# A change to a kernel

A Trainium2 kernel in raw Bass. Each change is traced through the code before it is run; then its result is given, and at the end why.

## The inputs

From the reference program:

~~~python
kernel_name = 'mk_gnn_preln_d4_gnn_r16_f4b2e1'
~~~

The reference program's inputs, by name, type and shape:

~~~text
x: float32 [6250, 128]
src: int32 [200000]
dst: int32 [200000]
edge_attr_16: float32 [200000, 16]
edge_type_8: int32 [200000]
L0_gnn_W_l: float32 [128, 128]
L0_gnn_b_l: float32 [128]
L0_gnn_W_r: float32 [128, 128]
L1_gnn_coeff: float32 [8, 2]
L1_gnn_W: float32 [3, 128, 128]
L1_gnn_h_bias: float32 [128]
L1_gnn_loop_weight: float32 [128, 128]
L2_gnn_Wq: float32 [128, 128]
L2_gnn_bq: float32 [128]
L2_gnn_Wk: float32 [128, 128]
L2_gnn_bk: float32 [128]
L2_gnn_Wv: float32 [128, 128]
L2_gnn_bv: float32 [128]
L2_gnn_We: float32 [16, 128]
L2_gnn_Wskip: float32 [128, 128]
L2_gnn_bskip: float32 [128]
L2_gnn_Wbeta: float32 [384, 1]
~~~

## The kernel

This version passes the check below. Parts that the changes do not touch are left out, as marked.

~~~python
import concourse.bass as bass
from concourse import mybir
from concourse.alu_op_type import AluOpType as ALU
from contextlib import ExitStack
F32 = mybir.dt.float32
I32 = mybir.dt.int32
U16 = mybir.dt.uint16
BF16 = mybir.dt.bfloat16
F16 = mybir.dt.float16
ACT = mybir.ActivationFunctionType
AX = mybir.AxisListType
ENGINE = mybir.EngineType
P = 128
N, D, E = 6250, 128, 200000
NB = -(-N // P)
# ... lines 16 to 22 left out
G = 8
TILES = -(-(E // P + NB) // (2 * G)) * 2 * G
GROUPS = TILES // G
ITERS = GROUPS // 2
WD, CS = 4, 2 + ED
WS = CS + 1
# ... lines 29 to 31 left out
K = 16
GC = 4
DEALS = EC // GC
GB = 4
RING = 4
TRASH = RING * P
CT = P // K
SPANS = -(-TILES // P)
CHUNKS = SPANS * CT
NOWHERE = DEALS * P
LIFT = 1 << 14
LOW = 64
BINS = 64
ATTR = 17
LB = 7
GAP = 256
CODE = 512
T16 = 16
LN_EPS = 1e-5
BINS_AHEAD = 4
BLOCKS = -(-DEALS // GB)
PADDED = BLOCKS * GB + 4
class Chain:
    def __init__(self, eng, sem):
        self.eng, self.sem, self.n = eng, sem, 0
    def link(self, ins):
        ins.then_inc(self.sem, 1)
        self.n += 1
        self.eng.wait_ge(self.sem, self.n)
def wide(stat, rows=NB):
    return stat.unsqueeze(2).to_broadcast([P, rows, D])
def part_of(r):
    return slice(r * LB, (r + 1) * LB)
def norm_moments(nc, chain, moments, stat, src, r, var_ready):
    here = part_of(r)
    for b in range(r * LB, (r + 1) * LB):
        last = nc.vector.bn_stats(moments[:, b, :], src[:, b, :])
# ... lines 69 to 81 left out
        last = nc.vector.tensor_scalar(tmp[:, b, :], src[:, b, :], stat[:, 0, b:b + 1], stat[:, 1, b:b + 1], ALU.subtract, ALU.mult)
# ... lines 83 to 89 left out
def norm_store(sp, table, h, ready, stored):
    rows = table.rearrange("(r b p) d -> r p b d", b=LB, p=P)
    for r in range(NB // LB):
        sp.wait_ge(ready, r + 1)
        sp.dma_start(rows[r], h[:, r * LB:(r + 1) * LB, :]).then_inc(stored, 16)
# ... lines 95 to 101 left out
def blocks_of(nc, engine, table, first, count, below=NB):
    _, values = nc.values_load_multi_w_load_instructions(
        table[0:1, bass.ds(first, count)], engines=(engine,), min_val=0, max_val=below - 1,
        skip_runtime_bounds_check_because="the sort writes block numbers below NB, and tiles below TILES")
    return values
def build(nc, x_in, src_in, dst_in, ea_in, et_in, wl_in, bl_in, wr_in, coeff_in, w1_in, hb_in, loop_in,
          wq_in, bq_in, wk_in, bk_in, wv_in, bv_in, we_in, wskip_in, bskip_in, wbeta_in, out):
    h_tab = nc.dram_tensor("h_tab", (NB * P, D), F32).ap()
    kv_tab = nc.dram_tensor("kv_tab", (NB * P, 2 * D), F32).ap()
    dealt_dst = nc.dram_tensor("dealt_dst", (TRASH * K + TILES * P, WD), BF16).ap()
    staged = nc.dram_tensor("staged", (NOWHERE + P, K * WS), I32).ap()
    by_src = nc.dram_tensor("by_src", (TILES * P, WS), I32).ap()
    by_dst = dealt_dst[TRASH * K:, :]
    with ExitStack() as keep:
        first_done = keep.enter_context(nc.semaphore("first_done"))
        sent_dst, sent_src = ([keep.enter_context(nc.semaphore(f"sent_{name}{r}")) for r in range(RING)] for name in ("dst", "src"))
        def sb(name, shape, dt=F32, where=keep):
            return where.enter_context(nc.sbuf_tensor(name, list(shape), dt))
# ... lines 120 to 130 left out
        before = sb("before", [P, P], F16)
        blk_dst = sb("blk_dst", [1, TILES], I32)
        blk_src = sb("blk_src", [1, TILES], I32)
        ends_src = sb("ends_src", [1, NB], I32)
        code = sb("guard_code", [P, NB, 1])
        rep_row = sb("guard_row", [P, NB, 1], I32)
        rep = sb("guard_edge", [P, NB, WS], I32)
# ... lines 138 to 140 left out
        with ExitStack() as edges:
            ranks_src = ranks_of("src", edges)
            words_src = sb("words_src", [P, EC, 2], F32, edges)
            chunk_row = sb("chunk_row", [P, CHUNKS], I32, edges)
            with ExitStack() as others:
# ... lines 146 to 149 left out
                owner = sb("owner", [BINS, TILES], F16, others)
                chunk_no = sb("chunk_no", [P, CHUNKS], F32, others)
                done_with = rank_phase(nc, x_in, src_in, dst_in, et_in, x, h, tmp, moments, stat, ident, place, minus, before, lane, blk_dst, blk_src,
                                       ends_src, eps, trash, ranks_dst, ranks_src, words_dst, words_src, h_tab, by_dst, staged, first_done,
# ... lines 154 to 162 left out
        with ExitStack() as sums1:
# ... lines 164 to 167 left out
            scan = [flat[:, n * TILES:(n + 1) * TILES].unsqueeze(2) for n in range(3)]
# ... lines 169 to 182 left out
def rank_phase(nc, x_in, src_in, dst_in, et_in, x, h, tmp, moments, stat, ident, place, minus, before, lane,
               blk_dst, blk_src, ends_src, eps, trash, ranks_dst, ranks_src, words_dst, words_src, h_tab, by_dst, staged, first_done,
               shift, ends, rises, owner, chunk_no):
    with ExitStack() as own:
        sb = lambda name, shape, dt=F32: own.enter_context(nc.sbuf_tensor(name, list(shape), dt))
        done_with = []
        def sem(name):
            done_with.append(own.enter_context(nc.semaphore(name)))
            return done_with[-1]
        chunk_dst, slot_dst, chunk_src, slot_src = ranks_dst[0], ranks_dst[1], ranks_src[0], ranks_src[1]
        src_i = sb("src_i", [P, EC], I32)
        dst_i, et_i = chunk_src[:].bitcast(I32), slot_src[:].bitcast(I32)
        bin_dst, bin_src = sb("bin_dst", [P, EC], BF16), sb("bin_src", [P, EC], BF16)
        after_zero = h[:].rearrange("p b d -> p (b d)")[:, TILES * WD // 2:]
# ... lines 197 to 200 left out
        int_a, int_b = (room[:, k * EC:(k + 1) * EC].bitcast(I32) for k in (2, 3))
# ... lines 202 to 211 left out
        tint = sb("tint", [BINS, 3], I32)
        upto = sb("upto", [BINS, DEALS + 1], I32)
        whole = sb("whole", [BINS, DEALS + 1])
        more = sb("more", [BINS, DEALS])
        back = sb("back", [BINS, DEALS])
        away = [sb(f"away{n}", [BINS, DEALS], I32) for n in range(3)]
        lane_bits = sb("lane_bits", [P, 2], I32)
        tile_no = sb("tile_no", [BINS, TILES], F16)
        lists = sb("lists", [BINS, DEALS + 1])
        stages = sb("stages", [BINS, DEALS + 1])
        rest = sb("rest", [BINS, 1])
        beyond = sb("beyond", [BINS, 1])
        line, rise = sb("line", [BINS, DEALS + 1]), sb("rise", [BINS, DEALS + 1], I32)
        high = sb("high", [BINS, DEALS + 1], I32)
        reached = sb("reached", [BINS, TILES], BF16)
        real = sb("real", [BINS, 1], BF16)
        zeros16 = sb("zeros16", [P, CQ], F16)
        first_idx, first_row = sb("first_idx", [P, 1], I32), sb("first_row", [P, D])
        banks = [own.enter_context(nc.psum_tensor(f"sort_ps{s}", [P, 4, 512], F32)) for s in range(2)]
        zero = h[:].rearrange("p b d -> p (b d)")[:, 0:TILES * WD // 2].bitcast(I32)
        x_loaded, idx_loaded, et_loaded, zeroed = sem("x_loaded"), sem("idx_loaded"), sem("et_loaded"), sem("zeroed")
        consts, built, zero_ready, x_padded = sem("consts"), sem("const_chain"), sem("zero_ready"), sem("x_padded")
        steps = sem("sort_steps")
        oh_ready = [sem(f"onehot_ready{s}") for s in range(2)]
        oh_used = [sem(f"onehot_used{s}") for s in range(2)]
        slot_used = [sem(f"slot_used{s}") for s in range(2)]
        mask_ready, mask_used, start_ready = sem("mask_ready"), sem("mask_used"), sem("start_ready")
        start_row_ready = [sem(f"start_row_ready{t}") for t in range(BINS_AHEAD)]
        row_bins_ready, row_sel_ready, row_found = sem("row_bins_ready"), sem("row_sel_ready"), sem("row_found")
        cnt_ready, tiles_ready, base_ready = sem("cnt_ready"), sem("tiles_ready"), sem("base_ready")
        more_ready, first_ready, firsts_read = sem("more_ready"), sem("first_ready"), sem("firsts_read")
        reached_ready, blk_ready, blk_used = sem("reached_ready"), sem("blk_ready"), sem("blk_used")
        var_ready, root_ready, h_ready, h_stored = sem("var0"), sem("root0"), sem("h0_ready"), sem("h0_stored")
        centred = sem("centred0")
        ZD, ZS = TILES * WD, K * WS
        ZEROS = 16 * 2
        SERVED = (-(-NB // 2), NB // 2)
        with nc.Block() as block:
            @block.sync
            def _(sp):
# ... lines 252 to 255 left out
                sp.dma_start(x[:, 0:NB - 1, :], x_in[0:(NB - 1) * P, :].rearrange("(b p) d -> p b d", p=P)).then_inc(x_loaded, 16)
                sp.dma_start(x[0:NT, NB - 1, :], x_in[(NB - 1) * P:N, :]).then_inc(x_loaded, 16)
# ... lines 258 to 271 left out
            def _(pool):
# ... lines 273 to 278 left out
                for table, size, base in ((place, P, 1), (minus, P, -1), (bins, BINS, 0), (tile_no, TILES, 0)):
                    ch.link(nc.gpsimd.iota(table[:], pattern=[[1 if base >= 0 else -1, size]], base=base, channel_multiplier=0,
# ... lines 281 to 287 left out
                keep_where(rest[:], ALU.not_equal, float(TILES), -NB, [[0, 1]])
# ... lines 289 to 291 left out
                for table, value in ((last_row, 1.0), (last_lift, K - 1.0)):
                    ch.link(nc.gpsimd.memset(table[:], 0.0))
                    ch.link(nc.gpsimd.memset(table[0:NB, P - 1:P], value))
# ... lines 295 to 297 left out
                ch.link(nc.gpsimd.memset(lower[:], 1.0))
                keep_where(lower[:], ALU.is_gt, 0.0, 0, [[1, BINS]], -1)
                ch.link(nc.gpsimd.memset(twice[:], 0.0))
                ch.link(nc.gpsimd.memset(twice[:, BINS:BINS + 1], 1.0))
                ch.link(nc.gpsimd.memset(real[:], 1.0))
                keep_where(real[:], ALU.is_ge, 0.0, -1, [[0, 1]])
                keep_where(real[:], ALU.is_ge, 0.0, NB - 1, [[0, 1]], -1)
                ch.link(nc.gpsimd.memset(eps[:], LN_EPS))
                ch.link(nc.gpsimd.memset(lane_bits[:], 0))
                for half in range(2):
                    ch.link(nc.gpsimd.iota(lane_bits[64 * half:64 * half + 64, half:half + 1], pattern=[[0, 1]],
                                           base=63 << 23, channel_multiplier=1 << 24))
                nc.gpsimd.memset(zeros16[:], 0.0).then_inc(consts, 1)
                ch.link(nc.gpsimd.memset(first_idx[:], 0))
                pool.indirect_dma_start(first_row[:], None, x_in, bass.IndirectOffsetOnAxis(ap=first_idx[:], axis=0)).then_inc(first_done, 16)
                pool.wait_ge(first_done, 16)
            @block.scalar
            def _(act):
                for r in range(NB // LB):
                    norm_root(nc, act, stat, eps, r, var_ready, root_ready)
                    if r:
                        norm_relu(nc, act, h, tmp, r - 1, centred, h_ready)
                norm_relu(nc, act, h, tmp, NB // LB - 1, centred, h_ready)
            @block.vector
            def _(dve):
                ch = Chain(dve, steps)
                nc.vector.memset(x[:, NB - 1, :], 0.0).then_inc(x_padded, 1)
                nc.vector.memset(zero, 0).then_inc(zero_ready, 1)
                for t in (dst_i, src_i, et_i):
                    ch.link(for_pads(lambda r, c: nc.vector.memset(t[r, c], 0)))
# ... lines 328 to 352 left out
                def rank(turn, bins_of, ranks, blk):
                    chunk, slot, first, opened = ranks
# ... lines 355 to 383 left out
                    by_group = lambda table: table.rearrange("p (g c) -> p g c", c=GC)
# ... lines 385 to 394 left out
                    nc.vector.memset(first[:, DEALS:], 0.0)
                    nc.vector.tensor_scalar(first[:, 0:DEALS], filled, 1.0, None, ALU.add)
# ... lines 397 to 400 left out
                    nc.vector.tensor_copy(blk[:].rearrange("p (c q) -> p c q", c=4), banks[1][0:1, :, 0:TILES // 4]).then_inc(blk_used, 1)
# ... lines 402 to 451 left out
            def _(pe):
                pe.wait_ge(consts, 1)
                for turn in range(2):
# ... lines 455 to 475 left out
                    for c in range(4):
                        last = nc.tensor.matmul(banks[1][0:1, c, 0:TILES // 4], real[:], reached[:, c * (TILES // 4):(c + 1) * (TILES // 4)],
# ... lines 478 to 503 left out
def tiles_of(table, count):
    return table.rearrange("(g j p) w -> g p j w", j=count, p=P)
def one_hot(nc, dve_out, place, places, tiles):
    return nc.vector.tensor_tensor(dve_out, place.unsqueeze(1).to_broadcast([P, tiles, P]),
                                   places.to_broadcast([P, tiles, P]), ALU.is_equal)
def sum_phase(nc, tag, acc, place, blk, sorted_edges, table):
    H, AHEAD, SUMS = G // 2, 2, 3
    Q16 = T16 // H
    QUADS = TILES // H
    with ExitStack() as own:
        sb = lambda name, shape, dt=F32: own.enter_context(nc.sbuf_tensor(f"{tag}_{name}", list(shape), dt))
        sem = lambda name: own.enter_context(nc.semaphore(f"{tag}_{name}"))
        words = [sb(f"words{b}", [P, T16, 3], I32) for b in range(3)]
        rows = [sb(f"rows{b}", [P, H, D]) for b in range(RING)]
        onehot = [sb(f"onehot{b}", [P, H, P]) for b in range(RING)]
        sums = [own.enter_context(nc.psum_tensor(f"{tag}_sums{b}", [P, H, GAP], F32)) for b in range(SUMS)]
        iota = own.enter_context(nc.psum_tensor(f"{tag}_iota", [P, P], F32))
        laid = sem("laid")
        words_ready = [sem(f"words_ready{b}") for b in range(3)]
        rows_ready = [sem(f"rows_ready{b}") for b in range(RING)]
        oh_ready, summed, added, cleared = sem("onehot_ready"), sem("pair_summed"), sem("added"), sem("cleared")
        pairs_of = lambda q: 2 * (q + 1)
        with nc.Block() as block:
            @block.sync
            def _(sp):
                blocks = tiles_of(sorted_edges, T16)
                for k in range(TILES // T16):
                    if k >= 3:
                        sp.wait_ge(summed, pairs_of((k - 2) * Q16 - 1))
                    sp.dma_start(words[k % 3][:], blocks[k][:, :, 0:3]).then_inc(words_ready[k % 3], 16)
            @block.gpsimd
            def _(pool):
                for q in range(QUADS):
                    b = q % RING
                    if q >= RING:
                        pool.wait_ge(summed, pairs_of(q - RING))
                    k, at = q // Q16, q % Q16 * H
                    if at == 0:
                        pool.wait_ge(words_ready[k % 3], 16 * (k // 3 + 1))
                    pool.nop(nofuse=True)
                    for j in range(H):
                        pool.indirect_dma_start(rows[b][:, j, :], None, table,
                                                bass.IndirectOffsetOnAxis(ap=words[k % 3][:, at + j, 0:1], axis=0)
                                                ).then_inc(rows_ready[b], 16)
            @block.vector
            def _(dve):
                def one_hots(q):
                    k, at = q // Q16, q % Q16 * H
                    if q >= RING:
                        dve.wait_ge(summed, pairs_of(q - RING))
                    if at == 0:
                        dve.wait_ge(words_ready[k % 3], 16 * (k // 3 + 1))
                    one_hot(nc, onehot[q % RING][:], iota[:], words[k % 3][:].bitcast(F32)[:, at:at + H, 2:3], H).then_inc(oh_ready, 1)
# ... lines 557 to 562 left out
                for q in range(QUADS):
                    if q + AHEAD < QUADS:
                        one_hots(q + AHEAD)
                    blocks = blocks_of(nc, ENGINE.DVE, blk, q * H, H)
                    for j in range(H):
                        if j % 2 == 0:
                            dve.wait_ge(summed, pairs_of(q - 1) + j // 2 + 1)
                        if q * H + j > 0:
                            dve.wait_ge(added, q * H + j)
                        a = acc[:, bass.ds(blocks[j], 1), :]
                        nc.vector.tensor_tensor(a, a, sums[q % SUMS][:, j:j + 1, 0:P], ALU.add).then_inc(added, 1)
            @block.tensor
            def _(pe):
                pe.wait_ge(cleared, 1)
                for q in range(QUADS):
# ... lines 578 to 580 left out
                    for j in range(H):
                        if j % 2 == 0 and q >= SUMS:
                            pe.wait_ge(added, (q - SUMS) * H + j + 2)
                        done = nc.tensor.matmul(sums[q % SUMS][:, j, 0:P], rows[b][:, j, :], onehot[b][:, j, :],
                                                start=True, stop=True)
                        if j % 2 == 1:
                            done.then_inc(summed, 1)
class Dealer:
    def __init__(self, nc, own, tag, ranks, carried, dt, span, place, table, sent, room=None):
        self.nc, self.carried, self.dt, self.span, self.place, self.table = nc, carried, dt, span, place, table
        self.chunk, self.slot, self.first, self.opened = ranks
        self.ints = 0 if dt == BF16 else 1
        sb = lambda name, shape, dt=F32: own.enter_context(nc.sbuf_tensor(f"{tag}_{name}", list(shape), dt))
        self.semaphores = []
        def sem(name):
            self.semaphores.append(own.enter_context(nc.semaphore(f"{tag}_{name}")))
            return self.semaphores[-1]
        used = [0]
        def wide(name, sizes):
            if room is None:
                return sb(name, [P] + sizes, dt)[:]
            n, at = 1, used[0]
# ... lines 603 to 606 left out
            return room[:, at:at + n].rearrange(f"p ({' '.join(names)}) -> p {' '.join(names)}", **dict(zip(names[1:], sizes[1:])))
# ... lines 608 to 619 left out
        self.moves, table = ps("moves"), ps("table")
        self.places, self.iota = table, table[:, GB * GC * K:GB * GC * K + P]
        self.in_slot = table[:, 0:GB * GC * K].rearrange("p (c k) -> p c k", k=K)
# ... lines 623 to 629 left out
    def frame(self, dve, k):
# ... lines 631 to 634 left out
        of = lambda table, at: table[:, at:at + n].unsqueeze(2).to_broadcast([BINS, n, P])
# ... lines 636 to 641 left out
        nc.vector.tensor_tensor(self.next[b][:, 0:n, :], iota, of(self.first, lo + 1), ALU.is_equal).then_inc(self.framed, 1)
        dve.wait_ge(self.parted, k + 1)
    def spread_out(self, dve, m, words):
# ... lines 645 to 649 left out
        at = lo % GB * GC
        in_slot = self.in_slot[:, at:at + n, :]
        to = self.filled[b][:, 0:n, :].rearrange("p c (k w) -> p c k w", k=K)
        for first, last, of in words:
            size = [P, n, K, last - first]
            done = nc.vector.tensor_tensor(to[:, :, :, first:last], in_slot.unsqueeze(3).to_broadcast(size),
# ... lines 656 to 665 left out
    def tensor(self, pe, g):
        nc, b, i, size = self.nc, g % 2, g % GB, K * self.carried
        k, m, at = g // GB % 2, g // self.span % 2, g % self.span * GC
# ... lines 669 to 679 left out
        if at == 0:
            pe.wait_ge(self.spread, g // self.span + 1)
        for c in range(GC):
            last = nc.tensor.matmul(sums, self.onehot_of(m, at + c), self.filled[m][:, at + c, :].rearrange("p (k w) -> p k w", k=K),
# ... lines 684 to 693 left out
    def framed_of(self, table, i):
        return table[:, i, :]
    def scalar(self, act, g):
# ... lines 697 to 706 left out
        if self.ints:
            nc.scalar.activation(self.out[r].bitcast(I32)[:, :, 0:1], dealt[:, :, 0:1], ACT.Copy)
# ... lines 709 to 711 left out
    def store(self, sp, g):
        pair, count = g // 2 % (RING // 2), min(2, DEALS - g)
        sp.wait_ge(self.copied, g + count)
        rows = self.table[g * P:(g + count) * P, :].rearrange("(t p) w -> p t w", p=P)
        sp.dma_start(rows, self.out_pairs[pair][:, 0:count, :].bitcast(I32)).then_inc(self.sent[pair], 16)
# ... lines 717 to 723 left out
class Scatterer(Dealer):
    def __init__(self, nc, own, tag, ranks, shift, carried, dt, span, place, trash, table, sent):
        Dealer.__init__(self, nc, own, tag, ranks, carried, dt, span, place, table, sent)
        self.table = table.rearrange("(r k) w -> r (k w)", k=K)
# ... lines 728 to 735 left out
        self.rows = own.enter_context(nc.sbuf_tensor(f"{tag}_rows", [P, RING], I32))
# ... lines 737 to 744 left out
    def lay(self, dve):
        nc = self.nc
        for to, of, n in ((self.chunk16, self.chunk, EC), (self.first16, self.first, DEALS + 1), (self.opened16, self.opened, DEALS)):
# ... lines 748 to 753 left out
    def frame(self, dve, k):
# ... lines 755 to 762 left out
        of = lambda table, at: table[:, at:at + GB].unsqueeze(1).to_broadcast([BINS, P, GB])
# ... lines 764 to 779 left out
    def framed_of(self, table, i):
        return table[:, :, i]
# ... lines 782 to 788 left out
    def scalar_out(self, act, g, out, dealt):
        r, size = g % RING, K * self.carried
        self.nc.scalar.activation(out, dealt, ACT.Copy)
        self.nc.scalar.activation(self.rows[:, r:r + 1], self.sums[g % 2][:, size:size + 1], ACT.Identity, bias=self.trash[:, r:r + 1]).then_inc(self.copied, 1)
    def gpsimd(self, pool, g):
# ... lines 794 to 796 left out
        pool.indirect_dma_start(self.table, bass.IndirectOffsetOnAxis(ap=self.rows[:, r:r + 1], axis=0),
                                self.out[r].rearrange("p k w -> p (k w)"), None).then_inc(self.sent[r], 16)
def span_tiles(m):
    return min(P, TILES - m * P)
class Chunks:
    def __init__(self, nc, own, ends, rises, owner, chunk_no, chunk_row):
        self.nc, self.ends, self.rises, self.owner, self.chunk_no, self.chunk_row = nc, ends, rises, owner, chunk_no, chunk_row
        sb = lambda name, shape: own.enter_context(nc.sbuf_tensor(f"chunks_{name}", list(shape), F32))
        sem = lambda name: own.enter_context(nc.semaphore(f"chunks_{name}"))
# ... lines 806 to 837 left out
    def vector_end(self, dve):
# ... lines 839 to 841 left out
        for rows, cols in ((slice(0, P), slice(0, full)), (slice(0, n), slice(full, CHUNKS))):
            ch.link(nc.vector.tensor_tensor(self.total[rows, cols], self.total[rows, cols], self.chunk_no[rows, cols], ALU.add))
            ch.link(nc.vector.tensor_scalar(self.chunk_row[rows, cols], self.total[rows, cols], -float(LIFT), float(NOWHERE), ALU.add, ALU.min))
def deal_phase(nc, ranks, shift, words, place, trash, table, sent, done_with, ends, rises, owner, chunk_no, chunk_row):
    with ExitStack() as own:
        deal = Scatterer(nc, own, "dst", ranks, shift, WD, BF16, GB, place, trash, table, sent)
# ... lines 848 to 881 left out
def sum_deal_phase(nc, acc, place, blk, sorted_edges, table, ranks, words_src, ea_in, room, staged, sent, done_with,
                   x, bias, w_raw, wl_in, bl_in, wr_in):
    H, AHEAD, cols, WORDS = G // 2, 2, D + 1, 4
    QUADS = TILES // H
    BATCH = ATTR * GC
    with ExitStack() as own:
        sb = lambda name, shape, dt=F32: own.enter_context(nc.sbuf_tensor(f"l0_{name}", list(shape), dt))
        rows_ready = [own.enter_context(nc.semaphore(f"l0_rows_ready{b}")) for b in range(RING)]
        done_here = []
        def sem(name):
            done_here.append(own.enter_context(nc.semaphore(f"l0_{name}")))
            return done_here[-1]
# ... lines 894 to 896 left out
        words = [sb(f"words{b}", [P, T16, WD], BF16) for b in range(WORDS)]
        index = [sb(f"index{b}", [P, T16, 1], I32) for b in range(WORDS)]
        rows = [sb(f"rows{b}", [P, H, cols]) for b in range(RING)]
# ... lines 900 to 902 left out
        indexed, oh_ready, summed, added, cleared = sem("indexed"), sem("onehot_ready"), sem("pair_summed"), sem("added"), sem("cleared")
        w_loaded = sem("w_loaded")
        pairs_of = lambda q: 2 * (q + 1)
        Q16 = T16 // H
        with nc.Block() as block:
            @block.sync
            def _(sp):
                blocks = tiles_of(sorted_edges, T16)
# ... lines 911 to 918 left out
                def load(k):
                    if k >= WORDS:
                        sp.wait_ge(summed, pairs_of((k - WORDS + 1) * Q16 - 1))
# ... lines 922 to 925 left out
                for q in range(QUADS):
                    if q % Q16 == 2 and WORDS <= q // Q16 + WORDS - 1 < TILES // T16:
                        load(q // Q16 + WORDS - 1)
# ... lines 929 to 939 left out
            def _(pool):
                for sem in done_with:
                    pool.sem_clear(sem)
                for q in range(QUADS):
                    b = q % RING
                    if q >= RING:
                        pool.wait_ge(summed, pairs_of(q - RING))
                    if q % Q16 == 0:
                        pool.wait_ge(indexed, q // Q16 + 1)
                    pool.nop(nofuse=True)
                    for j in range(H):
                        pool.indirect_dma_start(rows[b][:, j, 0:D], None, table,
                                                bass.IndirectOffsetOnAxis(ap=index[q // Q16 % WORDS][:, q % Q16 * H + j, :], axis=0)
# ... lines 953 to 958 left out
            def _(dve):
                def row_numbers(k):
                    if k >= WORDS:
                        dve.wait_ge(summed, pairs_of((k - WORDS + 1) * Q16 - 1))
# ... lines 963 to 965 left out
                def one_hots(q):
                    at = q % Q16 * H
                    if q >= RING:
                        dve.wait_ge(summed, pairs_of(q - RING))
                    one_hot(nc, onehot[q % RING][:], deal.iota, words[q // Q16 % WORDS][:, at:at + H, 2:3], H).then_inc(oh_ready, 1)
# ... lines 971 to 977 left out
                for b in range(RING):
                    nc.vector.memset(rows[b][:, :, D:cols], 1.0)
# ... lines 980 to 987 left out
                for q in range(QUADS):
                    if q % Q16 == 0 and q + 2 * Q16 < QUADS:
                        row_numbers(q // Q16 + 2)
# ... lines 991 to 994 left out
                    blocks = blocks_of(nc, ENGINE.DVE, blk, q * H, H)
                    for j in range(H):
                        if j % 2 == 0:
                            dve.wait_ge(summed, pairs_of(q - 1) + j // 2 + 1)
                        if q * H + j > 0:
                            dve.wait_ge(added, q * H + j)
                        a = acc[:, bass.ds(blocks[j], 1), :]
# ... lines 1002 to 1007 left out
            def _(pe):
                pe.wait_ge(cleared, 1)
                for q in range(QUADS):
# ... lines 1011 to 1015 left out
                    for j in range(H):
                        if j % 2 == 0 and q >= 2:
                            pe.wait_ge(added, (q - 2) * H + j + 2)
                        done = nc.tensor.matmul(sums[q % 2][:, j, 0:cols], onehot[b][:, j, :], rows[b][:, j, :],
                                                start=True, stop=True)
                        if j % 2 == 1:
                            done.then_inc(summed, 1)
    return deal.semaphores + done_here
def mean_phase(nc, acc, x, h, tmp, moments, stat, ident, eps, w_raw, h_tab, room, chunk_row, staged, by_src, done_with):
    with ExitStack() as own:
        sb = lambda name, shape, dt=F32: own.enter_context(nc.sbuf_tensor(f"l0n_{name}", list(shape), dt))
        sem = lambda name: own.enter_context(nc.semaphore(f"l0n_{name}"))
# ... lines 1028 to 1033 left out
        taken, turned, copied, product, summed = sem("taken"), sem("turned"), sem("copied"), sem("product"), sem("summed")
        var_ready, root_ready, centred, h_ready, h_stored = sem("var"), sem("root"), sem("centred"), sem("h_ready"), sem("h_stored")
        R = NB // LB
        FETCH = 6
        flat = room[:].rearrange("p c w -> p (c w)").bitcast(I32)
        fetched = [flat[:, n * K * WS:(n + 1) * K * WS] for n in range(FETCH)]
        fetch_ready, fetch_stored = ([sem(f"{name}{n}") for n in range(FETCH)] for name in ("fetch_ready", "fetch_stored"))
        SHARE = -(-CHUNKS // R)
        with nc.Block() as block:
            @block.sync
            def _(sp):
                rows = h_tab.rearrange("(r b p) d -> r p b d", b=LB, p=P)
                lists = by_src.rearrange("(t s k) w -> s t (k w)", s=CT, k=K)
                for k in range(CHUNKS):
                    sp.wait_ge(fetch_ready[k % FETCH], 16 * (k // FETCH + 1))
                    m, n = k // CT, span_tiles(k // CT)
                    sp.dma_start(lists[k % CT, m * P:m * P + n], fetched[k % FETCH][0:n]).then_inc(fetch_stored[k % FETCH], 16)
                    r = k // SHARE - 1
                    if k % SHARE == SHARE - 1 and r >= 0:
                        sp.wait_ge(h_ready, r + 1)
                        sp.dma_start(rows[r], h[:, part_of(r), :]).then_inc(h_stored, 16)
                for r in range(CHUNKS // SHARE - 1, R):
                    sp.wait_ge(h_ready, r + 1)
                    sp.dma_start(rows[r], h[:, part_of(r), :]).then_inc(h_stored, 16)
# ... lines 1058 to 1061 left out
            def _(pool):
                for k in range(CHUNKS):
# ... lines 1064 to 1066 left out
                    pool.indirect_dma_start(fetched[k % FETCH][0:n], None, staged, bass.IndirectOffsetOnAxis(ap=chunk_row[0:n, k:k + 1], axis=0)
# ... lines 1068 to 1086 left out
            def _(dve):
# ... lines 1088 to 1099 left out
                for r in range(R):
# ... lines 1101 to 1103 left out
                    nc.vector.tensor_tensor(x[:, part_of(r), :], x[:, part_of(r), :], ps_o[r % 2][:, 0:LB, :], ALU.add).then_inc(summed, 1)
                    dve.wait_ge(summed, r + 1)
# ... lines 1106 to 1110 left out
            def _(pe):
# ... lines 1112 to 1120 left out
                def multiply(r):
                    pe.wait_ge(copied, r + 1)
                    if r >= 2:
                        pe.wait_ge(summed, r - 1)
# ... lines 1125 to 1142 left out
        sb = lambda name, shape: own.enter_context(nc.sbuf_tensor(f"w_{name}", list(shape), F32))
        sem = lambda name: own.enter_context(nc.semaphore(f"w_{name}"))
# ... lines 1145 to 1152 left out
        sb = lambda name, shape: own.enter_context(self.nc.sbuf_tensor(f"w_{name}", list(shape), F32))
# ... lines 1154 to 1209 left out
def relation_phase(nc, acc, x, scan, place, minus, lane, ident, blk_dst, blk_src, by_dst, by_src, h_tab, coeff_in, of, weights_in):
    H, AHEAD, WORDS = G // 2, 2, 4
    QUADS, T4 = TILES // H, RING * H
    with ExitStack() as own:
        sb = lambda name, shape, dt=F32: own.enter_context(nc.sbuf_tensor(f"l1_{name}", list(shape), dt))
        sem = lambda name: own.enter_context(nc.semaphore(f"l1_{name}"))
        words = [sb(f"words{b}", [P, T16, WD], BF16) for b in range(WORDS)]
        places = [sb(f"places{b}", [P, T16, 2], I32) for b in range(WORDS)]
        index = [sb(f"index{b}", [P, T16, 1], I32) for b in range(WORDS)]
        weights = [sb(f"weights{b}", [P, T16, BASES]) for b in range(WORDS)]
        coeff = sb("coeff", [P, RELS, BASES])
        is_rel, products = sb("is_rel", [P, T16, RELS]), sb("products", [P, T16, BASES, RELS])
        rows = [sb(f"rows{b}", [P, H, D]) for b in range(RING)]
# ... lines 1223 to 1225 left out
        tile_no = sb("tile_no", [P, TILES, 1])
        power = sb("power", [P, T4, 2], I32)
# ... lines 1228 to 1234 left out
        table = own.enter_context(nc.psum_tensor("l1_table", [P, 512], F32))
        iota, iota_s = table[:, 0:P], table[:, P:2 * P]
        coeff_of = table[:, 2 * P:2 * P + RELS * BASES].rearrange("p (r b) -> p b r", b=BASES)
# ... lines 1238 to 1244 left out
        scaled, summed, added, cleared = sem("scaled"), sem("pair_summed"), sem("added"), sem("cleared")
# ... lines 1246 to 1248 left out
        spread = [sums[c // 2][:].rearrange("p (b j) w -> p b (j w)", b=2)[:, c % 2, 0:TILES // 4] for c in range(4)]
        pairs_of = lambda q: 2 * (q + 1)
        Q16 = T16 // H
        with nc.Block() as block:
            @block.sync
            def _(sp):
                sp.dma_start(coeff[:].rearrange("p r b -> p (r b)"),
                             coeff_in.rearrange("r b -> (r b)").unsqueeze(0).to_broadcast([P, RELS * BASES])).then_inc(coeff_loaded, 16)
                blocks_d, blocks_s = tiles_of(by_dst, T16), tiles_of(by_src, T16)
                for k in range(TILES // T16):
                    if k == WORDS:
                        of.sync(sp, *weights_in)
                    b, served = k % WORDS, (k - WORDS + 1) * Q16
# ... lines 1262 to 1268 left out
            def _(pool):
                nc.gpsimd.iota(tile_no[:].rearrange("p t a -> p (t a)"), pattern=[[CODE, TILES]], base=0, channel_multiplier=0,
                               allow_small_or_imprecise_dtypes=True).then_inc(numbered, 1)
                for q in range(QUADS):
                    b = q % RING
                    if q >= RING:
                        pool.wait_ge(summed, pairs_of(q - RING))
                    if q % Q16 == 0:
                        pool.wait_ge(indexed, q // Q16 + 1)
                    pool.nop(nofuse=True)
                    for j in range(H):
                        pool.indirect_dma_start(rows[b][:, j, :], None, h_tab,
                                                bass.IndirectOffsetOnAxis(ap=index[q // Q16 % WORDS][:, q % Q16 * H + j, :], axis=0)).then_inc(rows_ready[b], 16)
            @block.scalar
            def _(act):
                for q in range(QUADS):
                    b = q % RING
                    if q >= RING:
                        act.wait_ge(summed, pairs_of(q - RING))
                    if q % Q16 == 0:
                        act.wait_ge(weighed, q // Q16 + 1)
                    act.wait_ge(oh_ready, q + 1)
                    for j in range(H):
                        for k in range(BASES):
                            done = nc.scalar.activation(weighted[b][:, j, k, :], onehot[b][:, j, :], ACT.Copy,
                                                        scale=weights[q // Q16 % WORDS][:, q % Q16 * H + j, k:k + 1])
                    done.then_inc(scaled, 1)
            @block.vector
            def _(dve):
                ch = Chain(dve, steps)
                own_links = Chain(dve, links)
                def prepare(k):
                    b = k % WORDS
                    if k >= WORDS:
                        dve.wait_ge(summed, pairs_of((k - WORDS + 1) * Q16 - 1))
# ... lines 1304 to 1307 left out
                    nc.vector.tensor_tensor(is_rel[:], iota[:, 0:RELS].unsqueeze(1).to_broadcast([P, T16, RELS]),
                                            words[b][:, :, 3:4].to_broadcast([P, T16, RELS]), ALU.is_equal).then_inc(weighing, 1)
                    dve.wait_ge(weighing, 2 * k + 1)
                    nc.vector.tensor_tensor(products[:], is_rel[:].unsqueeze(2).to_broadcast([P, T16, BASES, RELS]),
                                            coeff_of.unsqueeze(1).to_broadcast([P, T16, BASES, RELS]),
# ... lines 1313 to 1315 left out
                def one_hots(q):
                    s, b, at = q % RING, q // Q16 % WORDS, q % Q16 * H
                    if q >= RING:
                        dve.wait_ge(scaled, q - RING + 1)
                    one_hot(nc, onehot[s][:], iota, words[b][:, at:at + H, 2:3], H).then_inc(oh_ready, 1)
                    if q >= RING:
                        dve.wait_ge(picked, q - RING + 1)
                    if at == 0:
                        dve.wait_ge(sready[b], 16 * (q // Q16 // WORDS + 1))
                    one_hot(nc, onehot_s[s][:], iota_s, places[b][:].bitcast(F32)[:, at:at + H, 1:2], H).then_inc(ohs_ready, 1)
                def add_up(q):
                    blocks = blocks_of(nc, ENGINE.DVE, blk_dst, q * H, H)
                    for j in range(H):
                        if j % 2 == 0:
                            dve.wait_ge(summed, pairs_of(q - 1) + j // 2 + 1)
                        if q * H + j > 0:
                            dve.wait_ge(added, q * H + j)
                        a = acc[:, bass.ds(blocks[j], 1), :]
# ... lines 1334 to 1337 left out
                def keep_edges(r):
                    dve.wait_ge(picked, (r + 1) * RING)
                    nc.vector.tensor_scalar(power[:], pick[:, :, 0:2].bitcast(I32), 23, None, ALU.logical_shift_right).then_inc(decoded, 1)
# ... lines 1341 to 1348 left out
                nc.vector.tensor_copy(table[:, 2 * P:2 * P + RELS * BASES], coeff[:].rearrange("p r b -> p (r b)"))
# ... lines 1350 to 1357 left out
                for c in range(4):
                    last = nc.vector.tensor_copy(numbers[:, c * (TILES // 4):(c + 1) * (TILES // 4)], spread[c])
                ch.link(last)
                nc.vector.memset(cont[:, 0:1, :], 0.0)
                ch.link(nc.vector.tensor_tensor(cont[:, 1:, :], numbers[:, 1:].unsqueeze(2), numbers[:, 0:TILES - 1].unsqueeze(2), ALU.is_equal))
# ... lines 1363 to 1365 left out
                for q in range(QUADS):
                    if q % Q16 == 0 and q + 2 * Q16 < QUADS:
                        prepare(q // Q16 + 2)
# ... lines 1369 to 1378 left out
            def _(pe):
                pe.wait_ge(blk_ready, 1)
                for c in range(4):
                    last = nc.tensor.matmul(spread[c], ones[:], blk_f[:, c * (TILES // 4):(c + 1) * (TILES // 4)], start=True, stop=True)
# ... lines 1383 to 1385 left out
                for q in range(QUADS):
# ... lines 1387 to 1399 left out
                    for j in range(H):
                        if j % 2 == 0 and q >= 2:
                            pe.wait_ge(added, (q - 2) * H + j + 2)
                        done = nc.tensor.matmul(sums[q % 2][:, j, :], rows[b][:, j, :], weighted[b][:, j].rearrange("p b n -> p (b n)"),
                                                start=True, stop=True)
                        if j % 2 == 1:
                            done.then_inc(summed, 1)
def guard_rows_of(nc, dve, ch, own, scan, code, rep_row, rows_ready):
    cont, codes, largest, ends_src = scan
    part = [own.enter_context(nc.sbuf_tensor(f"guard_part{n}", [P, NB, 1], I32)) for n in range(4)]
# ... lines 1410 to 1412 left out
    for first in range(0, NB, G):
        n = min(G, NB - first)
        ends = blocks_of(nc, ENGINE.DVE, ends_src, first, n, TILES)
        for j in range(n):
            last = nc.vector.tensor_copy(code[:, first + j:first + j + 1, :], largest[:, bass.ds(ends[j], 1), :])
# ... lines 1418 to 1430 left out
def project_phase(nc, acc, x, h, tmp, moments, stat, ident, eps, of, scan, code, kv_tab, qtab, skip, zs, dealt_src, rep_row, rep):
    QS, ZS = of.QS, of.ZS
    with ExitStack() as own:
        sb = lambda name, shape, dt=F32: own.enter_context(nc.sbuf_tensor(f"l2p_{name}", list(shape), dt))
        sem = lambda name: own.enter_context(nc.semaphore(f"l2p_{name}"))
# ... lines 1436 to 1441 left out
        turned, copied, product, summed = sem("turned"), sem("copied"), sem("product"), sem("summed")
# ... lines 1443 to 1447 left out
        with nc.Block() as block:
            @block.sync
            def _(sp):
                rows = kv_tab.rearrange("(r b p) c -> r p b c", b=LB, p=P)
                for r in range(R):
                    sp.wait_ge(kv_read, (r + 1) * LB)
                    sp.dma_start(rows[r], acc[:, part_of(r), :]).then_inc(kv_stored, 16)
                sp.wait_ge(kv_stored, 16 * R)
            @block.gpsimd
            def _(pool):
                pool.wait_ge(rows_ready, 1)
                pool.nop(nofuse=True)
                for b in range(NB):
                    pool.indirect_dma_start(rep[:, b, :], None, dealt_src, bass.IndirectOffsetOnAxis(ap=rep_row[:, b, :], axis=0)
# ... lines 1462 to 1485 left out
            def _(dve):
                ch = Chain(dve, steps)
                guard_rows_of(nc, dve, ch, own, scan, code, rep_row, rows_ready)
                for r in range(R):
                    dve.wait_ge(product, r + 1)
                    for n in range(2):
                        first, last = r * LB + 4 * n, min(r * LB + 4 * n + 4, (r + 1) * LB)
                        size = (last - first) * D
                        done = nc.vector.tensor_tensor(x[:, first:last, :].rearrange("p b d -> p (b d)"),
                                                       x[:, first:last, :].rearrange("p b d -> p (b d)"),
                                                       banks[2 * (r % 2) + n][:, 0:size], ALU.add)
                    done.then_inc(summed, 1)
                    dve.wait_ge(summed, r + 1)
# ... lines 1499 to 1512 left out
            def _(pe):
                def multiply(r):
                    pe.wait_ge(copied, r + 1)
                    if r >= 2:
                        pe.wait_ge(summed, r - 1)
# ... lines 1518 to 1533 left out
                def multiply2(r):
                    pe.wait_ge(copied2, r + 1)
                    pe.wait_ge(summed, R)
# ... lines 1537 to 1560 left out
def attend_phase(nc, whole, acc, qtab, h, rep, x, skip, ident, place, blk, by_src, kv_tab, moments, stat):
# ... lines 1562 to 1564 left out
    with ExitStack() as own:
        sb = lambda name, shape, dt=F32: own.enter_context(nc.sbuf_tensor(f"l2_{name}", list(shape), dt))
        sem = lambda name: own.enter_context(nc.semaphore(f"l2_{name}"))
        ps = lambda name, shape: own.enter_context(nc.psum_tensor(f"l2_{name}", shape, F32))
        AHEAD, SIZE = 8, Q * WS
        own_words = sb("words", [P, 4, SIZE], I32)
        lent = (moments[:].rearrange("p b c -> p (b c)").bitcast(I32), stat[:].rearrange("p n b -> p (n b)").bitcast(I32))
# ... lines 1572 to 1575 left out
        def carve(tiles, size):
            at = used[0]
            used[0] += tiles * size
            return room[:, at:at + tiles * size].rearrange("p (t c) -> p t c", t=tiles)
# ... lines 1580 to 1593 left out
        names = ("onehot_ready", "flipped", "flip_copied", "queried", "multiplied", "scored", "exped", "msg_ready", "summed", "added", "steps", "apart_ready")
        oh_ready, flipped, flip_copied, queried, multiplied, scored, exped, msg_ready, summed, added, steps, apart_ready = (sem(n) for n in names)
# ... lines 1596 to 1608 left out
        with nc.Block() as block:
            @block.sync
            def _(sp):
                rows = tiles_of(by_src, Q)
                for m in range(HALVES):
                    if m >= AHEAD:
                        sp.wait_ge(scored, m - AHEAD + 1)
                    sp.dma_start(words[m % AHEAD], rows[m]).then_inc(words_ready[m % AHEAD], 16)
            @block.gpsimd
            def _(pool):
                for b in range(NB):
                    pool.indirect_dma_start(whole[:, b, :], None, kv_tab, bass.IndirectOffsetOnAxis(ap=rep[:, b, 0:1], axis=0)
                                            ).then_inc(guard_rows, 16)
                for m in range(HALVES):
# ... lines 1623 to 1627 left out
                    for e in range(Q):
                        pool.indirect_dma_start(kv[s][:, q * Q + e, :], None, kv_tab,
                                                bass.IndirectOffsetOnAxis(ap=words[m % AHEAD][:, e, 0:1], axis=0)).then_inc(kv_ready[m % 4], 16)
# ... lines 1631 to 1661 left out
            def _(dve):
# ... lines 1663 to 1674 left out
                def add(i, n, e, blocks):
                    if e % 2 == 0:
                        dve.wait_ge(summed, i * T2 + (n * Q + e + 2))
                    dve.wait_ge(added, i * T2 + (n * Q + e + G))
                    a = acc[:, bass.ds(blocks[e], 1), :]
                    nc.vector.tensor_tensor(a, a, ps_s[:, e:e + 1, 0:C], ALU.add).then_inc(added, 1)
                def step(i, n):
                    s, q = half(n)
                    cut = slice(q * Q, (q + 1) * Q)
                    first = isinstance(i, int) and 4 * i + n == 0
                    heads = lambda ap, c: ap.rearrange("p t (n c) -> p t n c", n=HEADS)
                    blocks = None if first else blocks_of(nc, ENGINE.DVE, blk, i * T2 + (n - 1) * Q, Q)
# ... lines 1687 to 1716 left out
            def _(pe):
# ... lines 1718 to 1723 left out
                def sum_up(i, n):
                    s, q = half(n)
                    pe.wait_ge(msg_ready, 4 * i + (n + 1))
                    for e in range(Q):
                        nc.tensor.matmul(ps_s[:, e, 0:C], onehot[s][:, q * Q + e, :], msg[q][:, e, :], start=True, stop=True).then_inc(summed, 1)
# ... lines 1729 to 1746 left out
        sb = lambda name, shape, dt=F32: own.enter_context(nc.sbuf_tensor(f"l2b_{name}", list(shape), dt))
        sem = lambda name: own.enter_context(nc.semaphore(f"l2b_{name}"))
# ... lines 1749 to 1815 left out
        sem = lambda name: own.enter_context(nc.semaphore(name))
# ... lines 1817 to 1860 left out
~~~

## The check

Each version is built for the chip and then run in the instruction-level simulator with its race detector on. The run must end, and the outputs must be finite and agree with the reference within bounds. A version can fail by a data race, a semaphore race, a deadlock, NaN or inf, wrong values, a read of memory that it has not written, or a refusal by the build. The simulator fills memory that was never written with NaN and refuses most reads of bytes that still belong to an earlier tile.

## Change 1, to the kernel above

~~~diff
--- before.py
+++ after.py
@@ -519,6 +519,10 @@
         sums = [own.enter_context(nc.psum_tensor(f"{tag}_sums{b}", [P, H, GAP], F32)) for b in range(SUMS)]
         iota = own.enter_context(nc.psum_tensor(f"{tag}_iota", [P, P], F32))
         laid = sem("laid")
+        listed = [sb(f"listed{n}", [1, P], I32) for n in range(2)]
+        fetched = [sb(f"fetched{n}", [P, D]) for n in range(2)]
+        listed_ready = [sem(f"listed_ready{n}") for n in range(2)]
+        fetched_ready = [sem(f"fetched_ready{n}") for n in range(2)]
         words_ready = [sem(f"words_ready{b}") for b in range(3)]
         rows_ready = [sem(f"rows_ready{b}") for b in range(RING)]
         oh_ready, summed, added, cleared = sem("onehot_ready"), sem("pair_summed"), sem("added"), sem("cleared")
@@ -528,6 +532,18 @@
             def _(sp):
                 blocks = tiles_of(sorted_edges, T16)
                 for k in range(TILES // T16):
+                    if k % 3 == 0 and k + 2 < TILES // T16:
+                        n = k // 3
+                        t = (k + 3) * T16 - 1
+                        sp.dma_start(listed[n % 2][:], sorted_edges[t * P:(t + 1) * P, 0:1].rearrange("r w -> w r")).then_inc(listed_ready[n % 2], 16)
+                        sp.wait_ge(listed_ready[n % 2], 16 * (n // 2 + 1))
+                        if n >= 2:
+                            sp.wait_ge(summed, pairs_of((k - 3) * Q16 - 1))
+                        for first in range(0, P, 8):
+                            _, at = nc.values_load_multi_w_load_instructions(listed[n % 2][0:1, first:first + 8], engines=(ENGINE.SP,), min_val=0, max_val=NB * P - 1,
+                                skip_runtime_bounds_check_because="rows")
+                            for r in range(8):
+                                sp.dma_start(fetched[n % 2][first + r:first + r + 1, :], table[bass.ds(at[r], 1), :]).then_inc(fetched_ready[n % 2], 16)
                     if k >= 3:
                         sp.wait_ge(summed, pairs_of((k - 2) * Q16 - 1))
                     sp.dma_start(words[k % 3][:], blocks[k][:, :, 0:3]).then_inc(words_ready[k % 3], 16)
~~~

### Trace

1. The diff in order.
   - Hunk 1, in `sum_phase`: `listed0/1` (`[1, P]` I32, 512 bytes per partition each), `fetched0/1` (`[P, D]` F32, 512 bytes each), and semaphores `listed_ready0/1` and `fetched_ready0/1`. No PSUM is added.
   - Hunk 2, in the sync block of `sum_phase`: every third `k`, an index load, a wait on it, from `n >= 2` a wait on `summed`, then 16 batches of eight register loads, each followed by eight one-row DMAs from `table`.
   - Both hunks lie inside one function, and nothing outside it changes.

2. Sizes and trips. E // P = 1562 and NB = 49, so 1611 is rounded up to a multiple of 16: TILES = 1616. TILES // T16 = 101. The guard `k % 3 == 0 and k + 2 < 101` takes k = 0, 3, ..., 96, so n = 0..32 (k = 99 gives 101 < 101, false). The tile is t = 47 at k = 0 and t = 99*16 - 1 = 1583 at k = 96. Rows (t + 1) * 128 stay below 1616*128, so no slice leaves the edge table.

3. Index load. `sorted_edges[t * P:(t + 1) * P, 0:1].rearrange("r w -> w r")` is [1, 128], matching `listed[n % 2][:]`. It has a strided last dim, which the DMA page in the Trainium skill gives as one descriptor per element: 128, far below 65,535. If the source is I32 there is no cast.

4. Semaphore counts. At n = 0, `listed_ready[0]` is awaited at 16; at n = 1, `listed_ready[1]` at 16; at n = 2, `listed_ready[0]` at 32; at n = 32, `listed_ready[0]` at 16*17 = 272, its seventeenth increment. Each load is awaited before the next one on its slot, so two loads in flight never mix their counts.

5. Could the `summed` wait block for ever? Q16 = 16 // 4 = 4. At k = 6 it is `pairs_of(3 * 4 - 1)` = 24, which needs q = 11, whose words come from k = 2, already issued. At k = 96 it is `pairs_of(371)` = 744, needing q = 371, which is in k = 92. The old wait at k = 96 is `pairs_of((96 - 2) * 4 - 1)` = `pairs_of(375)` = 752, stronger. No cycle arises.

6. Are `fetched` writes ordered? At n = 0, 128 DMAs write the 128 rows of `fetched[0]`, each with `.then_inc(fetched_ready[n % 2], 16)`. At n = 2 the same rows are written again. Between them stand waits on `listed_ready[0]` and on `summed`. Neither is a wait on the row DMAs' own semaphore: `summed` comes from matmuls over `rows[b]`, which never read `fetched`. The Trainium skill's DMA page states that two DMAs through the same engine and queue are not ordered in their writes, and that only the completion semaphore orders them. No line waits on `fetched_ready`. So if this function is executed, the row DMAs' own completion counts are never awaited.

7. Is the function executed? The printed `build` does not show its later phase calls (lines 154 to 162 and 169 to 182 are left out), so the formats must tell. `build` makes two edge tables: `by_dst`, a view of `dealt_dst`, BF16 with WD = 4 columns, and `by_src`, I32 with WS columns.

8. Can `by_dst` be the `sorted_edges` of `sum_phase`? The passing body has `words = [sb(f"words{b}", [P, T16, 3], I32) ...]` and `sp.dma_start(words[k % 3][:], blocks[k][:, :, 0:3])`. With BF16 columns this would be a dtype cast on the SP queue, which the skill allows only from GpSimd. Bitcasting does not help: a row has 8 bytes, while three I32 words need 12. The live readers of `by_dst`, `sum_deal_phase` and `relation_phase`, use `words` of shape `[P, T16, WD], BF16` and a separate `index`.

9. Can `by_src` be it? `sum_phase` compares `words[...].bitcast(F32)[:, at:at + H, 2:3]` with the iota, so column 2 must be the place. In `relation_phase` the place of a `by_src` edge is `places[b][:].bitcast(F32)[:, at:at + H, 1:2]`, column 1. With `CS = 2 + ED`, column 2 appears to begin the attributes. A one-hot made from an attribute would give wrong sums, and the starting version is correct. So neither table fits the three-word format.

10. Do the layers need it? The weights of `build` form three groups. `wl, bl, wr` go with `sum_deal_phase` and `mean_phase` (tags `l0`, `l0n`). `coeff, w1, hb, loop` go with `relation_phase` (`l1`). `wq` through `wbeta` go with `project_phase` and `attend_phase` (`l2p`, `l2`). Each group has its own aggregation: `sum_deal_phase` adds into `acc`, `relation_phase` adds into `acc` in `add_up`, and `attend_phase` adds in `add`. The `coeff` layer has its own `add_up` in `relation_phase`, so that layer is not served by `sum_phase` either. No role is left for `sum_phase`, and no printed line calls it. It reads as a leftover helper for an older three-word I32 edge format.

11. Effect of the edit on an uncalled function. Python compiles the body without running it, so only syntax matters. The brackets of the `values_load_multi_w_load_instructions` call close after the keyword string, the indentation is consistent, and `ENGINE.SP` would be resolved only on a call. No instruction, buffer or semaphore is added to the built program. The row DMAs of step 6 are then never issued.

12. Remaining question: register loads. If executed, eight registers per batch are read from `listed[n % 2][0:1, first:first + 8]` after the `listed_ready` wait, bounded by `NB * P - 1`, matching a table of NB * P rows. The load itself raises no separate fault on the printed lines.

13. Weighing. The riskiest new access is the rewrite of `fetched[n % 2]` with no wait on `fetched_ready`; in a called function it might be a data race. What closes it is that the body's `words` format, `[P, T16, 3], I32` with the place in column 2, fits neither `dealt_dst` (BF16, WD) nor `by_src` (place in column 1), while all three layers have other aggregators. The call lines are left out, so a risk stays. The forecast is a program unchanged by the edit, which passes; should the function be called after all, the failure would be the data race.

Verdict before the run: it passes the check (chance of passing: 73 in 100).

### Result

The version was refused by the build.

~~~text
ValueError: Your last dimension for by_src ap.ap=[[19, 128]] isn't contiguous! This results in O(n) DMAs for 1 element each. Fix or silence with `dma_start(..., allow_slow_non_contiguous=True)` or `with nc.allow_non_contiguous_dma(reason=...)`, which add [1, 1] padding
  line 1874, in kernel: build(nc, *args)
  line 181, in build: sum_phase(nc, "l3", acc3, minus, blk_src, by_src, h_tab)
  line 531, in sum_phase: @block.sync
  line 538, in _: sp.dma_start(listed[n % 2][:], sorted_edges[t * P:(t + 1) * P, 0:1].rearrange("r w -> w r")).then_inc(listed_ready[n % 2], 16)
~~~

## Trying a fix

The build refuses the new `listed` load because its DRAM source `by_src` has ap [[19, 128]]. A row has 19 words, so `0:1` turned by `rearrange("r w -> w r")` leaves 128 single elements, 19 words apart, in the last dimension. The message also shows `build` calling `sum_phase` with `by_src` and `h_tab`, so step 6's row DMAs, whose counts are never awaited, are live. Nothing waits on `fetched_ready` before n = 2 rewrites `fetched[0]`, nor before the phase ends. The repair must load contiguous runs, here words 0 and 1 of each row, and let the registers take word 0 alone. It must also await each slot's 128 * 16 = 2048 increments. Two semaphores would reach 17 * 2048 = 34816; four stay at 9 * 2048 = 18432.

~~~diff
--- before.py
+++ after.py
@@ -520,8 +520,8 @@
         iota = own.enter_context(nc.psum_tensor(f"{tag}_iota", [P, P], F32))
         laid = sem("laid")
-        listed = [sb(f"listed{n}", [1, P], I32) for n in range(2)]
+        listed = [sb(f"listed{n}", [1, P, 2], I32) for n in range(2)]
         fetched = [sb(f"fetched{n}", [P, D]) for n in range(2)]
         listed_ready = [sem(f"listed_ready{n}") for n in range(2)]
-        fetched_ready = [sem(f"fetched_ready{n}") for n in range(2)]
+        fetched_ready = [sem(f"fetched_ready{n}") for n in range(4)]
         words_ready = [sem(f"words_ready{b}") for b in range(3)]
         rows_ready = [sem(f"rows_ready{b}") for b in range(RING)]
@@ -536,16 +536,19 @@
                         n = k // 3
                         t = (k + 3) * T16 - 1
-                        sp.dma_start(listed[n % 2][:], sorted_edges[t * P:(t + 1) * P, 0:1].rearrange("r w -> w r")).then_inc(listed_ready[n % 2], 16)
+                        sp.dma_start(listed[n % 2][:], sorted_edges[t * P:(t + 1) * P, 0:2].unsqueeze(0)).then_inc(listed_ready[n % 2], 16)
                         sp.wait_ge(listed_ready[n % 2], 16 * (n // 2 + 1))
                         if n >= 2:
                             sp.wait_ge(summed, pairs_of((k - 3) * Q16 - 1))
-                        for first in range(0, P, 8):
-                            _, at = nc.values_load_multi_w_load_instructions(listed[n % 2][0:1, first:first + 8], engines=(ENGINE.SP,), min_val=0, max_val=NB * P - 1,
+                            sp.wait_ge(fetched_ready[(n - 2) % 4], 16 * P * ((n - 2) // 4 + 1))
+                        for r in range(P):
+                            _, at = nc.values_load_multi_w_load_instructions(listed[n % 2][0:1, r, 0:1], engines=(ENGINE.SP,), min_val=0, max_val=NB * P - 1,
                                 skip_runtime_bounds_check_because="rows")
-                            for r in range(8):
-                                sp.dma_start(fetched[n % 2][first + r:first + r + 1, :], table[bass.ds(at[r], 1), :]).then_inc(fetched_ready[n % 2], 16)
+                            sp.dma_start(fetched[n % 2][r:r + 1, :], table[bass.ds(at[0], 1), :]).then_inc(fetched_ready[n % 4], 16)
                     if k >= 3:
                         sp.wait_ge(summed, pairs_of((k - 2) * Q16 - 1))
                     sp.dma_start(words[k % 3][:], blocks[k][:, :, 0:3]).then_inc(words_ready[k % 3], 16)
+                fetches = TILES // T16 // 3
+                for n in range(fetches - 2, fetches):
+                    sp.wait_ge(fetched_ready[n % 4], 16 * P * (n // 4 + 1))
             @block.gpsimd
             def _(pool):
~~~

Each source row now gives a run of two words, as the passing `words` load gives runs of three. Full counts order every reuse of `fetched`, and the last waits cover n = 31 and n = 32. The risks are 1 KiB more per partition for both `listed` buffers, two more semaphores, and single-register loads with 4224 row DMAs on SP. `guard_rows_of` already loads a single value at its last block, since 49 = 6 * 8 + 1, so passing is likelier than not. Chance of passing: 69 in 100.

The patched version passed the check.

The run confirms that the two-word source runs are accepted and the whole program passes; it was not run on a chip. The patch cures the refusal for the check and keeps the fetches. Loading contiguous runs was one way and not a must, since the message also offers an explicit allowance for the strided load; no run tried it. It gives up the batches of eight register loads. No run tested the `fetched_ready` waits alone, nor the need for four semaphores: no printed limit rules out 34816.

## Why change 1 failed

The deciding rule comes from the message: in raw Bass, as here, the builder refuses a DMA whose last dimension is not contiguous unless an allowance is given. Before the change, `sum_phase` loaded from this table through `blocks[k][:, :, 0:3]`, whose last dimension is three adjacent words, and that protected it. The refusal falls on the first trip, `k = 0`, before any row DMA is emitted.

The unawaited `fetched_ready` is likely a second fault by the printed lines, though no run reported it: of a DMA's own semaphore only the full completion count tells that its data has landed, and no line of change 1 awaits that count.

On a chip. The build refuses this version, so no program exists and nothing reaches a chip.

The trace in hindsight. Step 3 reached the right line, said "It has a strided last dim", and closed it on "128, far below 65,535". It took the descriptor count for the only limit and never asked whether the builder admits a strided last dimension without an allowance. The row width `WS` beside the one-column slice, and the absence of any allow argument, were printed.

Steps 9 to 11 then argued that `sum_phase` is never called, which is false; step 8, which rules out only `by_dst`, stands. Step 9 took column 1 of `places` for column 1 of `by_src`. But `places` is a two-column buffer `[P, T16, 2]`, and no printed line shows which columns fill it. Its remark that column 2 "appears to begin the attributes" is wrong too: the passing kernel calls `sum_phase` on `by_src`, and that function compares column 2 with the iota. The absence of a printed call proved nothing, and step 13 rested a pass on it.

Step 6 is right that no line waits on `fetched_ready`, but the failing version never reached its row DMAs, because the refusal comes first. Step 13 was therefore also wrong in its fallback, that a called function would fail by the data race.

To carry over. When a change adds a DMA that turns one column of a wider row-major table into a row, write out the step of the last dimension and look for an explicit allowance; a small descriptor count does not settle whether the builder accepts it. Do not treat a function as uncalled when the lines that would call it are left out.
